# A change to a kernel

A Trainium2 kernel in Tile for eight cores. Each change is traced through the code before it is run; then its result is given, and at the end why.

## The inputs

From the reference program:

~~~python
kernel_name = 'mk_rec_standalone_d1_rec_r8_242de6'
_drawn_inputs = setup_float32
def setup_float32(seed: int=0):
    np.random.seed(seed)
    _w = jnp.asarray
    def _rec_inputs():
        import jax
        import jax.numpy as jnp
        _rk = jax.random.key(0)
        r_x = -0.000718957 + 1.00057 * jax.random.normal(jax.random.fold_in(_rk, 1), (512, 40, 32), jnp.float32)
        return r_x
    r_x = _rec_inputs()
    def _L0_rec_setup():
        import jax, jax.numpy as jnp
        import numpy as np
        B, F0, D = (256, 40, 32)
        LAYER0, LAYER1 = (128, 128)
        key = jax.random.key(0)
        k1, k2, k3 = jax.random.split(key, 3)
        x = jax.random.normal(k1, (B, F0, D), dtype=jnp.float32)
        W0 = jax.random.normal(k2, (F0, F0, LAYER0), dtype=jnp.float32) * 0.05
        b0 = jnp.zeros((LAYER0,), dtype=jnp.float32)
        W1 = jax.random.normal(k3, (F0, LAYER0 // 2, LAYER1), dtype=jnp.float32) * 0.05
        b1 = jnp.zeros((LAYER1,), dtype=jnp.float32)
        return {'x': x, 'W0': W0, 'b0': b0, 'W1': W1, 'b1': b1}
    _L0_rec_all = _L0_rec_setup()
    _L0_rec_in = {k: v for k, v in _L0_rec_all.items() if k in ('W0', 'b0', 'W1', 'b1')}
    del _L0_rec_all
    return {'r_x': r_x, 'L0_rec_W0': _L0_rec_in['W0'], 'L0_rec_b0': _L0_rec_in['b0'], 'L0_rec_W1': _L0_rec_in['W1'], 'L0_rec_b1': _L0_rec_in['b1']}
def setup_float32(seed=0):
    import zlib
    import numpy as np
    out = dict(_drawn_inputs(seed))
    spreads = {'L0_rec_b0': (0.0, 0.312), 'L0_rec_b1': (0.0, 0.1)}
    factors = {}
    for name, (base, spread) in spreads.items():
        noise = np.random.default_rng([zlib.crc32(name.encode()), seed]).standard_normal(out[name].shape)
        drawn = base * np.exp(spread * noise) if base else spread * noise
        out[name] = jnp.asarray(drawn.astype(out[name].dtype))
    for name, factor in factors.items():
        out[name] = (out[name] * factor).astype(out[name].dtype)
    return out
def setup_inputs():
    return {k: jnp.asarray(v).astype(jnp.bfloat16) for k, v in setup_float32(0).items()}
~~~

## The kernel

This version passes the check below.

~~~python
from contextlib import ExitStack
import numpy as np
import ml_dtypes
from concourse import bass, mybir
BF = mybir.dt.bfloat16
F32 = mybir.dt.float32
ACTF = mybir.ActivationFunctionType
ALU = mybir.AluOpType
AX = mybir.AxisListType
F, D, R = 40, 32, 128
NB = 64
CHUNKS = [8, 8, 16, 16, 16]
STARTS = [sum(CHUNKS[:c]) for c in range(len(CHUNKS))]
SPREAD = "PDDDD"
ORDER = """
    S:00 S:01 S:02 q:00 q:02 W:3 S:10 q:10 W:2 S:11 L0:00 q:01 q:11 S:03 L0:01 S:12 q:03 L0:02 q:12 L0:03 S:13 r0:0
    W:1 S:20 q:13 S:21 R0:02 q:20 L0:10 h:01 L0:11 q:21 hc:012 L0:12 L0:13 h:00 r0:1 S:22 hc:002 S:23 q:22 L0:20 R0:12
    p:00 L0:21 q:23 L0:22 p:01 L0:23 p:02 S:30 r0:2 S:31 p:03 S:32 q:30 L1:00 R0:22 L1:01 p:04 q:31 S:33 L0:30 q:33
    L0:31 q:32 p:10 L1:02 p:11 L1:03 p:12 L0:32 p:13 L0:33 L1:04 r0:3 p:14 S:40 r1:0 S:41 R0:32 q:40 S:42 L1:10 R1:02
    p:20 q:41 L1:11 S:43 L0:40 q:42 p:21 L1:12 q:43 L1:13 p:22 L1:14 L0:41 r1:1 p:23 L0:42 L0:43 L1:20 p:24 r0:4
    L1:21 p:30 L1:22 R1:11 p:31 L1:23 p:32 L1:24 p:33 L1:30 r1:2 p:34 L1:31 p:40 L1:32 L1:33 p:41 L1:34 R1:21 p:42
    L1:40 r1:3 R0:41 L1:41 R1:32 p:43 L1:42 p:44 L1:43 L1:44 r1:4
""".split()
NT = 7
SW = (1, 3, 5, 7)
KR = 120
GD = (1, 8, 15)
GN = (7, 7, 6)
def input_shard_spec():
    return {"r_x": (("core_a", "core_b", "hbm"), None, None)}
def _pairs():
    rows = {}
    for g in range(3):
        for t in range(GN[g]):
            for p in range(39):
                rows[t, 40 * g + p] = divmod(41 * p + GD[g] + t, 40)
    for i in range(F):
        rows[6, 80 + i] = (i, i)
    assert len({frozenset(r) for r in rows.values()}) == 820
    return rows
def _consts():
    sel = np.zeros((104, 4, 128), np.float32)
    cd = np.zeros((128, NT, 56), np.float32)
    for (t, p), (i, j) in _pairs().items():
        base = 64 * (t % 2)
        sel[base + i, t // 2, p] = 1.0
        sel[base + j, t // 2, p] = 1.0
        if i == j:
            cd[p, t, 16 + i] = 2.0
        else:
            cd[p, t, 16 + i] = -1.0
            cd[p, t, 16 + j] = -1.0
    for p in range(64, 80):
        cd[p, 6, p - 64] = 1.0
    selh = np.zeros((64, 4, 128), np.float32)
    for p in range(128):
        for J in range(4):
            selh[4 * (p % 16) + J, J, p] = 1.0
    ident = np.eye(128, dtype=np.float32)
    bf = ml_dtypes.bfloat16
    first = np.zeros((128, 128), np.float32)
    first[0] = 1.0
    over_d = np.zeros((128, CHUNKS[-1] // 4, CHUNKS[-1]), np.float32)
    for k in range(CHUNKS[-1] // 4):
        for p in range(128):
            over_d[p, k, 4 * k + p // D] = 1.0
    return (sel.astype(bf).reshape(104, -1),
            np.concatenate([cd.reshape(128, -1), ident], 1).astype(bf),
            selh.astype(bf).reshape(64, -1),
            np.concatenate([first, over_d.reshape(128, -1)], 1).astype(bf))
def _ap(t, offset, dims):
    return bass.AP(tensor=t.tensor, offset=t.offset + offset, ap=[list(d) for d in dims])
def kernel(tc, ins, outs):
    nc = tc.nc
    x, w0, b0, w1, b1 = (ins[k][:] for k in ("r_x", "L0_rec_W0", "L0_rec_b0", "L0_rec_W1", "L0_rec_b1"))
    out = outs[0][:, :].rearrange("(r p) f -> p r f", r=8)
    c_sel, c_rest, c_selh, c_tail = _consts()
    d_sel = nc.inline_tensor(c_sel, name="c_sel")
    d_rest = nc.inline_tensor(c_rest, name="c_rest")
    d_selh = nc.inline_tensor(c_selh, name="c_selh")
    d_tail = nc.inline_tensor(c_tail, name="c_tail")
    NC = len(CHUNKS)
    ncol = [nb * D for nb in CHUNKS]
    colsl = [slice(s * D, (s + nb) * D) for s, nb in zip(STARTS, CHUNKS)]
    bsl = [slice(s, s + nb) for s, nb in zip(STARTS, CHUNKS)]
    rw = lambda r: r * R
    U0, U1 = 6, 19
    with (
        tc.sbuf_pool(name="const", bufs=1) as cp,
        tc.sbuf_pool(name="work", bufs=2) as wp,
        tc.tile_pool(name="scr", bufs=1, space=bass.MemoryType.DRAM) as dp,
        tc.psum_pool(name="ps_a", bufs=3) as pa,
        tc.psum_pool(name="ps_b", bufs=1) as pb,
        ExitStack() as late,
    ):
        xd = [dp.tile([F, n], BF, name=f"xd{c}") for c, n in enumerate(ncol)]
        wd = dp.tile([20 * (U0 + U1), R], BF, name="wd")
        sel = cp.tile([104, 4, 128], BF, name="sel")
        rest = cp.tile([128, NT * 56 + 128], BF, name="rest")
        cd = rest[:, 0:NT * 56].rearrange("p (t m) -> p t m", t=NT)
        ident = rest[:, NT * 56:]
        selh = cp.tile([64, 4, 128], BF, name="selh")
        groups = [[0, 1], [2], list(range(3, NC))]
        gcol = [slice(colsl[g[0]].start, colsl[g[-1]].stop) for g in groups]
        xt = [cp.tile([104, g.stop - g.start], BF, name=f"xt{k}") for k, g in enumerate(gcol)]
        wn = cp.tile([KR, NT, 128], BF, name="wn")
        wt = cp.tile([KR, NT, 128], BF, name="wt")
        v = cp.tile([KR, NT, 128], BF, name="v")
        w1s = [cp.tile([128, 4, 128], BF, name=f"w1s{i}") for i in range(5)]
        bias_b = cp.tile([128, 2], BF, name="bias_b")
        bias = cp.tile([128, 2], F32, name="bias")
        xa = [cp.tile([128, 5, n], BF, name=f"xa{c}") for c, n in enumerate(ncol)]
        ysum0 = cp.tile([128, NB], BF, name="ysum0")
        ysum1 = cp.tile([128, NB], BF, name="ysum1")
        junk = cp.tile([128, 256], BF, name="junk")
        scrap = cp.tile([128, D], BF, name="scrap")
        tiny = cp.tile([128, 2], BF, name="tiny")
        b1row = cp.tile([128, 128], BF, name="b1row")
        tail = cp.tile([128, 128 + CHUNKS[-1] * CHUNKS[-1] // 4], BF, name="tail")
        over_d = tail[:, 128:].rearrange("p (k m) -> p k m", m=CHUNKS[-1])
        def xcols(c):
            g = min(max(c - 1, 0), 2)
            return xt[g], slice(colsl[c].start - gcol[g].start, colsl[c].stop - gcol[g].start)
        late.enter_context(tc.manual_schedule())
        def load_x(e, g, part):
            lo, hi = (STARTS[groups[g][0]], STARTS[groups[g][-1]] + CHUNKS[groups[g][-1]])
            e.dma_start(out=xt[g][part:part + F, :].rearrange("p (b d) -> p b d", d=D),
                        in_=_ap(x, lo * F * D, [[D, F], [F * D, hi - lo], [1, D]]))
        def load_xd(e, c):
            e.dma_start(out=xd[c][:].rearrange("i (b d) -> i b d", d=D),
                        in_=_ap(x, STARTS[c] * F * D, [[D, F], [F * D, CHUNKS[c]], [1, D]]))
        def load_xa(e, c):
            e.dma_start(out=xa[c][:].rearrange("p i n -> p (i n)"),
                        in_=xd[c][:].rearrange("(a i) n -> a (i n)", i=5)[:, None, :].to_broadcast([8, 16, 5 * ncol[c]]))
        def upper(e, g):
            e.dma_start(out=wn[40 * g:40 * g + 39, 0:GN[g], :].rearrange("p t s -> p (t s)"),
                        in_=_ap(w0, rw(GD[g]), [[rw(41), 39], [1, rw(GN[g])]]))
        def lower(e, g):
            n = 40 - GD[g] - GN[g] + 1
            e.dma_start(out=wt[40 * g:40 * g + n, 0:GN[g], :],
                        in_=_ap(w0, rw(40 * GD[g]), [[rw(41), n], [rw(40), GN[g]], [1, R]]))
        def lower_wrapped(e, g):
            n = 40 - GD[g] - GN[g] + 1
            e.dma_start(out=wt[40 * g + n:40 * g + 39, 0:GN[g], :],
                        in_=_ap(wd[:], rw(20 * (n + GD[g] - 40 + U0) + 20 - GD[g]), [[rw(20), 39 - n], [rw(19), GN[g]], [1, R]]))
        def load_w1(e, i):
            e.dma_start(out=w1s[i][:].rearrange("p j s -> p (j s)"),
                        in_=_ap(w1, rw(64 * i), [[rw(320), 8], [rw(4), 16], [1, 4 * R]]))
        sp_, ac, po = nc.sync, nc.scalar, nc.gpsimd
        nc.vector.memset(tiny[:], 0.0)
        nc.vector.memset(wn[:], 0.0)
        nc.vector.memset(xt[0][32:64, :], 0.0)
        nc.vector.memset(junk[:], 0.0)
        nc.vector.memset(wt[:], 0.0)
        nc.vector.memset(xt[1][32:64, :], 0.0)
        nc.vector.memset(xt[2][32:64, :], 0.0)
        nc.vector.memset(b1row[:], 0.0)
        half = rw(10)
        for e, u, lo, hi in ((sp_, U1, 21, U0), (ac, U0, 1620 - 41 * U0, 0)):
            e.dma_start(out=_ap(wd[:], rw(20 * hi), [[2 * half, u], [half, 2], [1, half]]),
                        in_=_ap(w0, rw(lo), [[rw(41), u], [half, 2], [1, half]]))
        nc.scalar.activation(tiny[:, 0:1], tiny[:, 1:2], ACTF.Square)
        load_x(sp_, 0, 0)
        ac.dma_start(out=sel[:].rearrange("p t m -> p (t m)"), in_=d_sel[:, :])
        load_x(sp_, 0, 64)
        upper(po, 0)
        upper(po, 1)
        upper(po, 2)
        po.dma_start(out=wn[80:120, 6, :], in_=_ap(w0, 0, [[rw(41), 40], [1, R]]))
        lower(ac, 1)
        lower(sp_, 0)
        lower(po, 2)
        lower_wrapped(sp_, 0)
        lower_wrapped(ac, 2)
        lower_wrapped(sp_, 1)
        sp_.dma_start(out=rest[:], in_=d_rest[:, :])
        load_xd(po, 0)
        load_x(sp_, 1, 0)
        load_x(sp_, 1, 64)
        with nc.allow_non_contiguous_dma(reason="biases"):
            po.dma_start(out=bias_b[:, 0:1], in_=_ap(b0, 0, [[1, 128], [1, 1]]))
        load_xd(po, 1)
        sp_.dma_start(out=selh[:].rearrange("p j m -> p (j m)"), in_=d_selh[:, :])
        load_xa(sp_, 0)
        load_w1(po, 0)
        load_w1(sp_, 1)
        load_w1(po, 2)
        load_xa(sp_, 1)
        load_w1(po, 3)
        load_w1(po, 4)
        load_x(sp_, 2, 0)
        load_x(sp_, 2, 64)
        for c in range(2, NC):
            load_xd(po, c)
        with nc.allow_non_contiguous_dma(reason="biases"):
            po.dma_start(out=bias_b[:, 1:2], in_=_ap(b1, 0, [[1, 128], [1, 1]]))
        po.dma_start(out=b1row[0:1, :], in_=_ap(b1, 0, [[128, 1], [1, 128]]))
        po.dma_start(out=tail[:], in_=d_tail[:, :])
        z, z1, r0, h0, h1, hr, sps = {}, {}, {}, {}, {}, {}, {}
        def sums(c, k):
            if k == 0:
                z[c] = wp.tile([128, NT, ncol[c]], BF, name="z", bufs=3)
            xs, cs = xcols(c)
            sps[c, k] = pa.tile([128, 2, 512], F32, name="sp", tag="sp")
            for t in range(2 * k, min(2 * k + 2, NT)):
                part = slice(64 * (t % 2), 64 * (t % 2) + F) if t < 6 else slice(0, 104)
                nc.tensor.matmul(sps[c, k][:, t % 2, :ncol[c]], lhsT=sel[part, k, :],
                                 rhs=xs[part, cs], start=True, stop=True)
        def squares(c, k):
            m = min(2, NT - 2 * k)
            nc.scalar.activation(z[c][:, 2 * k:2 * k + m, :], sps[c, k][:, 0:m, :ncol[c]], ACTF.Square)
        def layer0(c, k):
            if k == 0:
                h0[c] = pb.tile([128, 512], F32, name="h0", tag="h0")
            for t in range(2 * k, min(2 * k + 2, NT)):
                nc.tensor.matmul(h0[c][:, :ncol[c]], lhsT=v[:, t, :], rhs=z[c][0:KR, t, :], start=t == 0, stop=t == NT - 1)
        def relu0(c):
            r0[c] = wp.tile([128, ncol[c]], BF, name="r0", bufs=3)
            nc.scalar.activation(r0[c][:], h0[c][:, :ncol[c]], ACTF.Relu, bias=bias[:, 0:1], scale=0.5)
        def spread_mm(c, k):
            n = ncol[c]
            if c not in hr:
                hr[c] = wp.tile([128, 4, n], BF, name="hr", bufs=3)
            ps = pa.tile([128, 2, 512], F32, name="sp", tag="sp")[:, :, :n]
            sps[c, "h", k] = ps
            for q in range(2):
                nc.tensor.matmul(ps[:, q, :], lhsT=selh[:, 2 * k + q, :], rhs=r0[c][0:64, :], start=True, stop=True)
        def spread_cp(c, k, e):
            (e.copy if e is nc.scalar else e.tensor_copy)(hr[c][:, 2 * k:2 * k + 2, :], sps[c, "h", k])
        def spread_dma(c):
            hr[c] = wp.tile([128, 4, ncol[c]], BF, name="hr", bufs=3)
            for a in range(8):
                (nc.gpsimd if a in SW else nc.sync).dma_start(out=hr[c][16 * a:16 * a + 16, :, :], in_=r0[c][0:64, :])
        def reduce_d(dst, src, e):
            with nc.allow_low_precision("sums are accumulated in fp32 and rounded once"):
                if e == 1:
                    for b in range(src.shape[1] // D):
                        nc.scalar.activation(scrap[128 - src.shape[0]:, :], src[:, b * D:(b + 1) * D], ACTF.Copy, accum_out=dst[:, b:b + 1])
                    return
                nc.vector.tensor_reduce(dst, src.rearrange("p (b d) -> p b d", d=D), axis=AX.X, op=ALU.add)
        def red0(c, e):
            reduce_d(ysum0[64:128, bsl[c]], r0[c][64:128, :], e)
        def product(c, i):
            n = ncol[c]
            z1[c, i] = wp.tile([128, 4, n], BF, name="z1", bufs=8)
            nc.vector.tensor_mul(z1[c, i][:], hr[c][:], xa[c][:, i, None, :].to_broadcast([128, 4, n]))
        def layer1(c, i):
            n = ncol[c]
            if i == 0:
                if c == NC - 2:
                    h1[c] = pa.tile([128, 2, 512], F32, name="sp", tag="sp")[:, 0, :]
                else:
                    h1[c] = pb.tile([128, 512], F32, name="h1", tag="h1")[:]
            if c == NC - 1:
                layer1_rows(c, i)
                return
            for J in range(4):
                nc.tensor.matmul(h1[c][:, :n], lhsT=w1s[i][:, J, :], rhs=z1[c, i][:, J, :], start=(i, J) == (0, 0), stop=(i, J) == (4, 3))
        def layer1_rows(c, i):
            for k in range(ncol[c] // 128):
                ps = h1[c][:, 128 * k:128 * (k + 1)]
                if i == 0:
                    nc.tensor.matmul(ps, lhsT=tail[:, 0:128], rhs=b1row[:, :], start=k == 0, stop=False)
                for J in range(4):
                    nc.tensor.matmul(ps, lhsT=z1[c, i][:, J, 128 * k:128 * (k + 1)], rhs=w1s[i][:, J, :], start=False, stop=(i, J, k) == (4, 3, ncol[c] // 128 - 1))
        def relu1(c):
            n = ncol[c]
            r0[c, 1] = wp.tile([128, n], BF, name="r1")
            if c < NC - 1:
                nc.scalar.activation(r0[c, 1][:], h1[c][:, :n], ACTF.Relu, bias=bias[:, 1:2])
            else:
                nc.scalar.activation(r0[c, 1][:, 0:n // 2], h1[c][:, 0:n // 2], ACTF.Relu)
                nc.vector.tensor_scalar_max(r0[c, 1][:, n // 2:n], h1[c][:, n // 2:n], 0.0)
        def red1(c, e):
            reduce_d(ysum1[:, bsl[c]], r0[c, 1][:], e)
        def direct0(yp, lo, hi):
            nc.tensor.matmul(yp[:, 0:64], lhsT=ysum0[64:128, lo:hi], rhs=ident[64:128, 64:128], start=True, stop=True)
        def send(k):
            cc.remote_dma_broadcast_einops(every[k][:], mine[k][:], remote_sem=cc.sems[k], repeat="R p f -> S p R f")
        def send_most():
            n = STARTS[NC - 1]
            yp = pa.tile([128, 2, 512], F32, name="sp", tag="sp")[0:n, 0, 0:192]
            direct0(yp, 0, n)
            nc.tensor.matmul(yp[:, 64:192], lhsT=ysum1[:, 0:n], rhs=ident[:, :], start=True, stop=True)
            nc.scalar.copy(mine[0][:], yp)
            send(0)
        def last_direct():
            yl = pb.tile([128, 512], F32, name="h0", tag="h0")[0:CHUNKS[-1], 0:192]
            direct0(yl, STARTS[NC - 1], NB)
            nc.scalar.copy(mine[1][:, 0:64], yl[:, 0:64])
            return yl
        def send_last(yl):
            c = NC - 1
            nk = ncol[c] // 128
            for k in range(nk):
                nc.tensor.matmul(yl[:, 64:192], lhsT=over_d[:, k, :], rhs=r0[c, 1][:, 128 * k:128 * (k + 1)], start=k == 0, stop=k == nk - 1)
            nc.vector.tensor_copy(mine[1][:, 64:192], yl[:, 64:192])
            send(1)
        def store(lo, hi, k):
            cc.wait_inc(cc.sems[k], 16, acquire=[every[k][:]])
            nc.sync.dma_start(out=out[lo:hi], in_=every[k][:])
        def keep_warm(k):
            assert not h1
            warm = pb.tile([128, 256], F32, name="warm", tag="h1")
            for _ in range(k):
                nc.tensor.matmul(warm[:], lhsT=junk[:, 0:128], rhs=junk[:, 0:256], start=True, stop=True)
        keep_warm(13)
        def pair_weights():
            nc.vector.tensor_add(v[:, 0:4, :], wn[:, 0:4, :], wt[:, 0:4, :])
            nc.vector.tensor_add(v[:, 4:7, :], wn[:, 4:7, :], wt[:, 4:7, :])
            nc.vector.tensor_copy(bias[:, 0:1], bias_b[:, 0:1])
        def square_weights():
            dps = pb.tile([128, 128], F32, name="dps", tag="h1")
            for t in range(NT):
                nc.tensor.matmul(dps[64:120, :], lhsT=cd[0:KR, t, :], rhs=v[:, t, :], start=t == 0, stop=t == NT - 1)
            nc.vector.tensor_copy(v[64:120, 6, :], dps[64:120, :])
        def second_bias():
            nc.vector.tensor_copy(bias[:, 1:2], bias_b[:, 1:2])
        def start_h(c):
            relu0(c)
            if SPREAD[c] == "D":
                spread_dma(c)
            if 0 < c < NC - 1:
                load_xa(nc.sync, c + 1)
        stages = {
            "S": sums, "q": squares, "L0": layer0, "r0": start_h, "h": spread_mm,
            "hc": lambda c, k, e: spread_cp(c, k, (None, nc.scalar, nc.vector)[e]),
            "p": product, "L1": layer1, "r1": relu1, "R0": red0, "R1": red1,
            "W": keep_warm,
        }
        before = {"L0:00": pair_weights, "L0:02": square_weights, "r1:0": second_bias}
        last = STARTS[NC - 1]
        early = {item for item in ORDER if item[0] == "R" and (int(item[3]) < NC - 1)}
        sent = False
        cc = None
        for n_done, item in enumerate(ORDER):
            name, at = item.split(":")
            at = [int(a) for a in at] if name != "W" else [int(at)]
            if item == "p:20":
                every = [cp.tile([n, 8, 192], BF, name=f"every{n}") for n in (last, NB - last)]
                mine = [cp.tile([n, 192], BF, name=f"mine{n}") for n in (last, NB - last)]
                cc = late.enter_context(tc.collective(
                    replica_groups=[list(range(8))], shared_outs=[e[:] for e in every], sems=2))
            if item in before:
                before[item]()
            stages[name](*at)
            if not sent and name == "L1" and early <= set(ORDER[:n_done]):
                send_most()
                sent = True
            if item == f"L1:{NC - 1}3":
                yl = last_direct()
        assert sent
        store(0, last, 0)
        send_last(yl)
        store(last, NB, 1)
~~~

## The check

Each version is built for the chip and then run in the instruction-level simulator with its race detector on. The run must end, and the outputs must be finite and agree with the reference within bounds. A version can fail by a data race, a semaphore race, a deadlock, NaN or inf, wrong values, a read of memory that it has not written, or a refusal by the build. The simulator fills memory that was never written with NaN and refuses most reads of bytes that still belong to an earlier tile. Tile gives a tile its slot at its first write; tiles of one tag take their slots in the order in which the code first writes them, while other ready work may be reordered; a deadlock over slots is found when the kernel is built.

## Change 1, to the kernel above

~~~diff
--- before.py
+++ after.py
@@ -13,13 +13,13 @@
 STARTS = [sum(CHUNKS[:c]) for c in range(len(CHUNKS))]
 SPREAD = "PDDDD"
 ORDER = """
-    S:00 S:01 S:02 q:00 q:02 W:3 S:10 q:10 W:2 S:11 L0:00 q:01 q:11 S:03 L0:01 S:12 q:03 L0:02 q:12 L0:03 S:13 r0:0
-    W:1 S:20 q:13 S:21 R0:02 q:20 L0:10 h:01 L0:11 q:21 hc:012 L0:12 L0:13 h:00 r0:1 S:22 hc:002 S:23 q:22 L0:20 R0:12
-    p:00 L0:21 q:23 L0:22 p:01 L0:23 p:02 S:30 r0:2 S:31 p:03 S:32 q:30 L1:00 R0:22 L1:01 p:04 q:31 S:33 L0:30 q:33
-    L0:31 q:32 p:10 L1:02 p:11 L1:03 p:12 L0:32 p:13 L0:33 L1:04 r0:3 p:14 S:40 r1:0 S:41 R0:32 q:40 S:42 L1:10 R1:02
-    p:20 q:41 L1:11 S:43 L0:40 q:42 p:21 L1:12 q:43 L1:13 p:22 L1:14 L0:41 r1:1 p:23 L0:42 L0:43 L1:20 p:24 r0:4
-    L1:21 p:30 L1:22 R1:11 p:31 L1:23 p:32 L1:24 p:33 L1:30 r1:2 p:34 L1:31 p:40 L1:32 L1:33 p:41 L1:34 R1:21 p:42
-    L1:40 r1:3 R0:41 L1:41 R1:32 p:43 L1:42 p:44 L1:43 L1:44 r1:4
+    S:10 S:11 q:10 S:00 q:11 W:2 S:01 q:01 W:2 S:02 q:02 W:2 S:03 q:00 W:1 S:12 D:0 q:03 q:12 L0:00 L0:01 L0:02
+    L0:03 S:13 S:20 r0:0 S:21 q:13 L0:10 R0:02 q:20 h:00 L0:11 hc:002 q:21 L0:12 L0:13 h:01 S:22 r0:1 hc:012 S:23
+    q:22 L0:20 R0:12 p:00 L0:21 q:23 L0:22 p:01 S:40 p:02 S:41 q:40 S:42 p:03 L0:23 L1:00 p:04 q:42 L1:01 S:43 p:10
+    r0:2 L1:02 p:11 q:41 L1:03 p:12 L1:04 q:43 p:13 S:30 r1:0 S:31 q:30 p:14 S:32 L1:10 R1:02 q:31 R0:22 L1:11 S:33
+    L0:30 q:32 L0:31 p:20 q:33 L1:12 L0:32 p:21 L0:33 L1:13 r0:3 L1:14 p:22 L0:40 r1:1 L0:41 R1:11 p:23 L0:42 L0:43
+    L1:20 p:24 r0:4 L1:21 R0:32 R0:41 L1:22 p:30 L1:23 p:31 L1:24 p:32 L1:30 p:33 r1:2 L1:31 R1:22 p:34 L1:32 L1:33
+    p:40 L1:34 p:41 L1:40 r1:3 p:42 L1:41 R1:32 p:43 L1:42 p:44 L1:43 L1:44 r1:4
 """.split()
 NT = 7
 SW = (1, 3, 5, 7)
@@ -326,9 +326,9 @@
             "S": sums, "q": squares, "L0": layer0, "r0": start_h, "h": spread_mm,
             "hc": lambda c, k, e: spread_cp(c, k, (None, nc.scalar, nc.vector)[e]),
             "p": product, "L1": layer1, "r1": relu1, "R0": red0, "R1": red1,
-            "W": keep_warm,
+            "W": keep_warm, "D": lambda c: square_weights(),
         }
-        before = {"L0:00": pair_weights, "L0:02": square_weights, "r1:0": second_bias}
+        before = {"L0:00": pair_weights, "r1:0": second_bias}
         last = STARTS[NC - 1]
         early = {item for item in ORDER if item[0] == "R" and (int(item[3]) < NC - 1)}
         sent = False
~~~

### Trace

1. The diff, hunk by hunk.
 - `ORDER` is rewritten. Chunk 1 starts before chunk 0, chunk 4 sums before chunk 3, and a new item `D:0` appears. Touched: pool tags `sp` (3 slots), `z` (3), `h0` (1), `h1` (1), `r0` and `hr` (3), `z1` (8).
 - `R1:21` becomes `R1:22`, so that reduction moves to VectorE.
 - `stages` gains `"D": lambda c: square_weights()`.
 - `before` loses `"L0:02": square_weights`. It keeps `"L0:00": pair_weights` and `"r1:0": second_bias`. Touched: `v`, `dps` (tag `h1`), `cd`, `bias`.

2. Parsing of the new item. `name, at = item.split(":")` on `D:0` gives `D` and `"0"`. Then `at = [0]`, and the one-argument lambda is called as `stages["D"](0)`. The arity fits, and `square_weights` is defined before `stages`. `D:0` is not a key of `before`, so no hook runs ahead of it. This closes as a matter of Python.

3. Who writes `v` before `D:0`? The new first line reads `... S:03 q:00 W:1 S:12 D:0 q:03 q:12 L0:00 L0:01 L0:02`. Items ahead of `D:0` are of kinds `S`, `q` and `W` only.
 - `S` writes `sps`, reading `sel` and `xt`.
 - `q` writes `z`.
 - `W` writes `warm`, reading `junk`.
 - The memsets before the loop cover `tiny`, `wn`, three `xt` bands, `junk`, `wt` and `b1row`. None covers `v`.
 - The DMAs write `wd`, `xt`, `wn`, `wt`, `rest`, `xd`, `bias_b`, `selh`, `xa`, `w1s`, `b1row`, `sel` and `tail`. None writes `v`.

 The bulk writers of `v` are the two adds in `pair_weights`: `nc.vector.tensor_add(v[:, 0:4, :], wn[:, 0:4, :], wt[:, 0:4, :])` and its partner for 4:7. They run through `before["L0:00"]`, three items after `D:0`.

4. What does `D:0` read? For t = 0 the line is `nc.tensor.matmul(dps[64:120, :], lhsT=cd[0:KR, t, :], rhs=v[:, t, :], start=t == 0, ...)`. The moving operand is `v[:, 0, :]`, 120 partitions by 128 bf16. For t = 3 and t = 6 it is `v[:, 3, :]` and `v[:, 6, :]`. All seven slices are read, and none has been written in code order.

 Could the scheduler still put the adds first? Dependencies follow the code's accesses: the adds come later, so they are ordered after the matmuls as writes following reads. Nothing orders a matmul after them. Under `tc.manual_schedule()` the emission order also places the matmuls first.

5. What gives `v` its slot? A tile takes its slot at its first write. In code order that is now `nc.vector.tensor_copy(v[64:120, 6, :], dps[64:120, :])`, which itself depends on the matmuls reading `v`. So the reads refer to a tile with no content. Whether they are stopped as a read of unwritten bytes or fetch the NaN fill, the underlying access is a read of never-written memory. How the builder handles a read ahead of the slot is not printed, so a refusal or cycle there remains a small possibility.

6. Could the values escape by being overwritten? `pair_weights` later writes `v[:, 4:7, :]`, which covers `v[64:120, 6, :]` and discards the diagonal result. The diagonal weights at rows 80 to 119 would then lack their correction, and rows 64 to 79 would hold `wn + wt` rather than the derived linear terms. So even a permissive read would leave layer 0 wrong. The fault cannot be masked.

7. `sp` slots: does the new order wedge TensorE? `S:10 S:11 S:00` fill three slots; `S:01` and `S:02` follow `q:10` and `q:11`. `S:03` can take a slot that `q:01` or `q:02` frees, ahead of `q:00`. `q:00` needs only `S:00`, and the ACT items before it are `q:10 q:11 q:01 q:02`, none of which needs `S:03`. Later, `S:40 S:41 q:40 S:42 q:42 S:43 q:41 q:43 S:30` also has each reused slot's reader ahead without a cycle. Closed.

8. Single-slot tags.
 - `h0`: `L0:10` follows `r0:0`, `L0:20` follows `r0:1`, `L0:30` follows `r0:2`, `L0:40` follows `r0:3`, and `last_direct` follows `r0:4`.
 - `h1`: warm tiles and `dps` precede `L1:00`; `L1:10` follows `r1:0`, `L1:20` follows `r1:1`, and `L1:40` follows `r1:2`. Chunk 3 takes an `sp` slot.
 - `assert not h1` holds, because the last `W` precedes `L1:00`.

 No cycle appears.

9. Three-slot tags. `z` is allocated in the order 1, 0, 2, 4, 3. `z[4]` replaces `z[0]` after `L0:03`, and `z[3]` replaces `z[1]` after `L0:13`. `hr[3]` replaces `hr[0]` after `p:04`. `r0[3]` replaces `r0[0]` after `h:01` and `R0:02`, and `r0[4]` replaces `r0[1]` after `R0:12`. All readers precede the replacement.

10. The send condition. `early` holds `R0:02 R0:12 R0:22 R0:32 R1:02 R1:11 R1:22 R1:32`. The last is `R1:32`, after `L1:41`, so `send_most` runs at `L1:42`. `last_direct` runs after `L1:43`, and `R0:41` has already filled the last columns of `ysum0`. `R1:22` takes the `tensor_reduce` branch, inside the same low-precision allowance. Closed.

11. Weighing. The reordered chunks close on their slots. The hoist of `square_weights` does not: `rhs=v[:, t, :]` runs before `pair_weights` has produced any byte of `v`, on every schedule. The forecast is a failure as a read of memory never written. NaN on the way or a build stop is a lesser possibility as the form of the report.

Verdict before the run: it reads memory that it has not written, or goes out of bounds (chance of passing: 2 in 100).

### Result

The version read memory that it had not written, or went out of bounds.

~~~text
concourse.bass_interp.WorkerFailure: Worker process crashed during simulation: 1 (exit code 1), 2 (exit code 1), 3 (exit code 1), 5 (exit code 1), 6 (exit code 1), 7 (exit code 1), 8 (exit code 1)
Worker 1 raised RuntimeError: Attempt to read data for sbuf tensor v_122 (id: 14) accessed memory that's uninitialized
(The other workers' errors are in this exception's `raised`, and on stderr.)
~~~

## Trying a fix

Steps 3 to 6 found it: the uninitialized sbuf tensor `v_122` (id 14), which worker 1 reports, is `v`, read by `square_weights` at `D:0`. A repair must run `pair_weights` first; keying it to `D:0` keeps the hoist. The other workers' errors are not printed.

~~~diff
--- before.py
+++ after.py
@@ -329,5 +329,5 @@
             "W": keep_warm, "D": lambda c: square_weights(),
         }
-        before = {"L0:00": pair_weights, "r1:0": second_bias}
+        before = {"D:0": pair_weights, "r1:0": second_bias}
         last = STARTS[NC - 1]
         early = {item for item in ORDER if item[0] == "R" and (int(item[3]) < NC - 1)}
~~~

Both adds now fill all seven slices of `v` before the matmuls of `D:0`, and the diagonal copy follows them, so `L0:00` reads finished weights. `S:03` precedes `q:00`, but only the tile of `S:00` is still unread there, so two of three `sp` slots can be free. The other tags close as traced. What remains is an ordering fault elsewhere in the long new order that the early crash hid. Chance of passing: 88 in 100.

The patched version passed the check.

The run confirms that with `pair_weights` keyed to `D:0` the whole new `ORDER` passes; the patched version was not run on a chip. The patch cures the fault: the adds now fill `v` ahead of its reader. It gives up no part of the change, and it adds no order beyond the need except that the small copy into `bias[:, 0:1]`, which shares the hook, moves forward too.

## Why change 1 failed

The rule that decides, that a read needs an earlier write, comes from the check. Before the change the hooks at `L0:00` and `L0:02` kept that order.

A chip would be harmed too (not run): the matmuls would use leftover bytes, and the later add to `v[:, 4:7, :]` would erase rows 80 to 119 of `v[:, 6, :]`. The code settles that.

The trace in hindsight. The forecast was right, by the real cause. Steps 3 and 4 decided it.

Step 6 is false in "rows 64 to 79 would hold `wn + wt` rather than the derived linear terms". `cd[p, 6, p - 64] = 1.0` for p from 64 to 79 passes those rows through, so `wn + wt` is their right value. Only rows 80 to 119 lose their correction, which is enough for the step's conclusion.

The doubt in step 5 about a refusal or cycle at build is settled: the simulation started and stopped on the read. The patched version keeps the new `ORDER`, so its run bears out in the simulator that the order closes, as steps 7 to 10 concluded.

To carry over. When a preparation step is moved to its own item in an order list, check that the hook which fills its input tile still runs ahead of that item. Look for the first writer of each tile it reads.
